# Rebalancing of the slab-quantization schedule across the attention groups, with earlier slab loads and a later output-projection weight split

A Trainium2 kernel in raw Bass, reviewed for correctness before it was run.

## The reference

~~~python
import numpy as np
import jax
import jax.numpy as jnp
def _softmax(x, axis=-1):
    return jax.nn.softmax(x, axis=axis)
def _gelu(x):
    return jax.nn.gelu(x, approximate=True)
def _silu(x):
    return jax.nn.silu(x)
def _sigmoid(x):
    return jax.nn.sigmoid(x)
def _layernorm(x, axis=-1, eps=1e-05):
    m = jnp.mean(x, axis=axis, keepdims=True)
    v = jnp.var(x, axis=axis, keepdims=True)
    return (x - m) / jnp.sqrt(v + eps)
def _scatter_add(tgt, idx, src, axis=0):
    return tgt.at[idx].add(src)
def _segment_sum(src, seg, n):
    return jax.ops.segment_sum(src, seg, n)
kernel_name = 'mk_decoder_preln_d1_seqx_r4_25f238'
def setup_inputs(seed: int=0):
    np.random.seed(seed)
    _w = jnp.asarray
    def _rec_inputs():
        import jax
        import jax.numpy as jnp
        _rk = jax.random.key(seed)
        x = -0.000125 + 0.9999 * jax.random.normal(jax.random.fold_in(_rk, 1), (16, 128, 512), jnp.float32)
        _lenS = 128 - jax.random.randint(jax.random.fold_in(_rk, 7), (16,), 0, max(1, 128 // 4) + 1, jnp.int32)
        _lenS2 = 128 - jax.random.randint(jax.random.fold_in(_rk, 8), (16,), 0, max(1, 128 // 4) + 1, jnp.int32)
        _ctx_2048P = jax.random.normal(jax.random.fold_in(_rk, 11), (16, 16, 512), jnp.float32)
        _ctx_2048c = jax.random.dirichlet(jax.random.fold_in(_rk, 511), 0.3 * jnp.ones((16,), jnp.float32), (16, 128))
        _ctx_2048t = jnp.einsum('bsk,bkd->bsd', _ctx_2048c, _ctx_2048P)
        _ctx_2048t = _ctx_2048t * jax.lax.rsqrt(jnp.mean(jnp.square(_ctx_2048t)) + 1e-12) * 0.953939
        ctx_2048 = -0.000514642 + 1.00011 * (_ctx_2048t + 0.3 * jax.random.normal(jax.random.fold_in(_rk, 611), (16, 128, 512), jnp.float32))
        _validS = jnp.arange(128)[None, :] < _lenS[:, None]
        _validS2 = jnp.arange(128)[None, :] < _lenS2[:, None]
        _causal = jnp.tril(jnp.ones((128, 128), dtype=bool))
        mask_BxS2_bk0 = jnp.logical_not(jnp.broadcast_to(_validS2[:, :], (16, 128)))
        return (x, ctx_2048, mask_BxS2_bk0)
    x, ctx_2048, mask_BxS2_bk0 = _rec_inputs()
    def _L0_attn_setup():
        import jax, jax.numpy as jnp
        import numpy as np
        import math
        B, S, D, H = (4, 512, 512, 16)
        HD = D // H
        def _alibi_slopes(n_heads):
            return jnp.asarray([2.0 ** (-8.0 / n_heads * (h + 1)) for h in range(n_heads)], dtype=jnp.float32)
        key = jax.random.key(seed)
        ks = jax.random.split(key, 10)
        w = lambda k: jax.random.normal(k, (D, D), dtype=jnp.float32) * 0.02
        b = lambda k: jax.random.normal(k, (D,), dtype=jnp.float32) * 0.01
        return {'hidden_states': jax.random.normal(ks[0], (B, S, D), dtype=jnp.float32), 'Wq': w(ks[1]), 'bq': b(ks[2]), 'Wk': w(ks[3]), 'bk': b(ks[4]), 'Wv': w(ks[5]), 'bv': b(ks[6]), 'Wo': w(ks[7]), 'bo': b(ks[8]), 'alibi_slopes': _alibi_slopes(H)}
    _L0_attn_all = _L0_attn_setup()
    _L0_attn_in = {k: v for k, v in _L0_attn_all.items() if k in ('Wq', 'bq', 'Wk', 'bk', 'Wv', 'bv', 'Wo', 'bo', 'alibi_slopes')}
    del _L0_attn_all
    def _L0_xattn_setup():
        import jax, jax.numpy as jnp
        import numpy as np
        key = jax.random.key(seed)
        k1, k2, k3 = jax.random.split(key, 3)
        B, S, D, M = (8, 512, 512, 128)
        hidden_states = jax.random.normal(k1, (B, S, D), dtype=jnp.float32)
        memory_tokens = jax.random.normal(k2, (B, M, D), dtype=jnp.float32)
        memory_mask = jax.random.randint(k3, (B, M), 0, 2).astype(jnp.bool_)
        return {'hidden_states': hidden_states, 'memory_tokens': memory_tokens, 'memory_mask': memory_mask}
    _L0_xattn_all = _L0_xattn_setup()
    _L0_xattn_in = {k: v for k, v in _L0_xattn_all.items() if k in ()}
    del _L0_xattn_all
    def _L0_ffn_setup():
        import jax, jax.numpy as jnp
        import numpy as np
        B, S, H, I = (1, 64, 512, 1536)
        def _quantized_matmul(x, w, scale):
            wq = w.astype(jnp.float8_e4m3fn).astype(x.dtype)
            y = jnp.einsum('bsi,io->bso', x, wq)
            return y * scale
        key = jax.random.key(seed)
        ks = jax.random.split(key, 7)
        return {'x': jax.random.normal(ks[0], (B, S, H), dtype=jnp.float32), 'gate_w': jax.random.normal(ks[1], (H, I), dtype=jnp.float32) * 0.02, 'up_w': jax.random.normal(ks[2], (H, I), dtype=jnp.float32) * 0.02, 'down_w': jax.random.normal(ks[3], (I, H), dtype=jnp.float32) * 0.02, 'gate_scale': jax.random.uniform(ks[4], (I,), dtype=jnp.float32, minval=0.5, maxval=1.5), 'up_scale': jax.random.uniform(ks[5], (I,), dtype=jnp.float32, minval=0.5, maxval=1.5), 'down_scale': jax.random.uniform(ks[6], (H,), dtype=jnp.float32, minval=0.5, maxval=1.5)}
    _L0_ffn_all = _L0_ffn_setup()
    _L0_ffn_in = {k: v for k, v in _L0_ffn_all.items() if k in ('gate_w', 'up_w', 'down_w', 'gate_scale', 'up_scale', 'down_scale')}
    del _L0_ffn_all
    return {'x': x, 'ctx_2048': ctx_2048, 'mask_BxS2_bk0': mask_BxS2_bk0, 'L0_attn_Wq': _L0_attn_in['Wq'], 'L0_attn_bq': _L0_attn_in['bq'], 'L0_attn_Wk': _L0_attn_in['Wk'], 'L0_attn_bk': _L0_attn_in['bk'], 'L0_attn_Wv': _L0_attn_in['Wv'], 'L0_attn_bv': _L0_attn_in['bv'], 'L0_attn_Wo': _L0_attn_in['Wo'], 'L0_attn_bo': _L0_attn_in['bo'], 'L0_attn_alibi_slopes': _L0_attn_in['alibi_slopes'], 'L0_ffn_gate_w': _L0_ffn_in['gate_w'], 'L0_ffn_up_w': _L0_ffn_in['up_w'], 'L0_ffn_down_w': _L0_ffn_in['down_w'], 'L0_ffn_gate_scale': _L0_ffn_in['gate_scale'], 'L0_ffn_up_scale': _L0_ffn_in['up_scale'], 'L0_ffn_down_scale': _L0_ffn_in['down_scale']}
def reference(x, ctx_2048, mask_BxS2_bk0, L0_attn_Wq, L0_attn_bq, L0_attn_Wk, L0_attn_bk, L0_attn_Wv, L0_attn_bv, L0_attn_Wo, L0_attn_bo, L0_attn_alibi_slopes, L0_ffn_gate_w, L0_ffn_up_w, L0_ffn_down_w, L0_ffn_gate_scale, L0_ffn_up_scale, L0_ffn_down_scale):
    import jax
    import jax.numpy as jnp
    def _L0_attn_ref(hidden_states, Wq, bq, Wk, bk, Wv, bv, Wo, bo, alibi_slopes):
        import jax, jax.numpy as jnp
        import numpy as np
        import math
        B, S, D, H = (4, 512, 512, 16)
        HD = D // H
        def _alibi_slopes(n_heads):
            return jnp.asarray([2.0 ** (-8.0 / n_heads * (h + 1)) for h in range(n_heads)], dtype=jnp.float32)
        Bn, t, _ = hidden_states.shape
        split = lambda x: x.reshape(Bn, t, H, HD).transpose(0, 2, 1, 3)
        q = split(hidden_states @ Wq.T + bq)
        k = split(hidden_states @ Wk.T + bk)
        v = split(hidden_states @ Wv.T + bv)
        scores = jnp.einsum('bhsd,bhtd->bhst', q, k)
        pos = jnp.arange(t)
        rel = (pos[None, :] - pos[:, None]).astype(scores.dtype)
        bias = alibi_slopes[:, None, None] * rel
        scores = (scores + bias[None]) / math.sqrt(HD)
        scores = 30.0 * jnp.tanh(scores / 30.0)
        causal = pos[:, None] >= pos[None, :]
        scores = jnp.where(causal[None, None], scores, -jnp.inf)
        probs = jax.nn.softmax(scores, axis=-1)
        ctx = jnp.einsum('bhst,bhtd->bhsd', probs, v)
        ctx = ctx.transpose(0, 2, 1, 3).reshape(Bn, t, D)
        return ctx @ Wo.T + bo
    def _L0_xattn_ref(hidden_states, memory_tokens, memory_mask):
        import jax, jax.numpy as jnp
        import numpy as np
        B, S, D = hidden_states.shape
        scale = 1.0 / jnp.sqrt(jnp.asarray(D, hidden_states.dtype))
        scores = jnp.einsum('bsd,bmd->bsm', hidden_states, memory_tokens) * scale
        neg_inf = jnp.asarray(-1e+30, scores.dtype)
        scores = jnp.where(memory_mask[:, None, :], scores, neg_inf)
        attn = jax.nn.softmax(scores, axis=-1)
        readout = jnp.einsum('bsm,bmd->bsd', attn, memory_tokens)
        valid_b = jnp.any(memory_mask, axis=-1)
        out = jnp.where(valid_b[:, None, None], readout, jnp.zeros_like(readout))
        return out
    def _L0_ffn_ref(x, gate_w, up_w, down_w, gate_scale, up_scale, down_scale):
        import jax, jax.numpy as jnp
        import numpy as np
        B, S, H, I = (1, 64, 512, 1536)
        def _quantized_matmul(x, w, scale):
            wq = w.astype(jnp.float8_e4m3fn).astype(x.dtype)
            y = jnp.einsum('bsi,io->bso', x, wq)
            return y * scale
        gate = jax.nn.silu(_quantized_matmul(x, gate_w, gate_scale))
        up = _quantized_matmul(x, up_w, up_scale)
        fuse = gate * up
        return _quantized_matmul(fuse, down_w, down_scale)
    x = x + _L0_attn_ref(_layernorm(x, axis=-1), L0_attn_Wq, L0_attn_bq, L0_attn_Wk, L0_attn_bk, L0_attn_Wv, L0_attn_bv, L0_attn_Wo, L0_attn_bo, L0_attn_alibi_slopes)
    x = x + _L0_xattn_ref(_layernorm(x, axis=-1), ctx_2048, mask_BxS2_bk0)
    x = x + _L0_ffn_ref(_layernorm(x, axis=-1), L0_ffn_gate_w, L0_ffn_up_w, L0_ffn_down_w, L0_ffn_gate_scale, L0_ffn_up_scale, L0_ffn_down_scale)
    return x
_drawn_inputs = setup_inputs
def setup_inputs(seed=0):
    import zlib
    import numpy as np
    out = dict(_drawn_inputs(seed))
    spreads = {}
    factors = {'L0_attn_Wq': 7.435,
     'L0_attn_bq': 53.141,
     'L0_attn_Wk': 7.128,
     'L0_attn_bk': 64.0,
     'L0_attn_bv': 8.0,
     'L0_attn_bo': 6.472,
     'L0_attn_alibi_slopes': 4.259}
    for name, (base, spread) in spreads.items():
        noise = np.random.default_rng([zlib.crc32(name.encode()), seed]).standard_normal(out[name].shape)
        drawn = base * np.exp(spread * noise) if base else spread * noise
        out[name] = jnp.asarray(drawn.astype(out[name].dtype))
    for name, factor in factors.items():
        out[name] = (out[name] * factor).astype(out[name].dtype)
    return out
~~~

## The kernel before

This version passed the check below.

Parts that the change does not touch are left out, as marked.

~~~python
from contextlib import ExitStack
import concourse.bass as bass
from concourse import mybir
B, S, D, H, F = 16, 128, 512, 16, 1536
HD = D // H
P = 128
KT = D // P
GT = 4
G = B // GT
TG = GT * S
HG = H // 4
FT = F // P
EPS = 1e-5
CAP = 30.0
X_SCALE = float(D) ** -0.5
NEG = 1e30
UNBOUNDED = 3e38
EXPONENT_BITS = 0x7F800000
MIN_NORMAL = 2.0 ** -6
ROUNDER = 1.5 * 2.0 ** 20
OVERFLOWS = 2.0 ** 128 / 464.0
ALU = mybir.AluOpType
ACT = mybir.ActivationFunctionType
AX = mybir.AxisListType
F32 = mybir.dt.float32
F32R = mybir.dt.float32r
U32 = mybir.dt.uint32
I32 = mybir.dt.int32
U8 = mybir.dt.uint8
Q_BANK, K_BANK, S_BANK, C_BANK, E_BANK = 0, 1, 2, 6, 7
T2_BANK, RO_BANK, XS_BANK, PT_BANK = 2, 3, 4, 5
F_BANK = 5
Q_BUFS = 6
SLABS = 3 * FT
GU_SLABS = 2 * FT
PLACES = (4, 5, 10, 11, 0, 1, 6, 7, 2, 3, 8, 9)
DOWN_FIRST = 8
ROUNDED = ((0, 2, 1, 2), (4, 4, 0, 2)) + ((4, 3, 0, 2),) * (G - 2)
FLAGGED = ((0, 0, 1, 1), (4, 5, 0, 2)) + ((3, 5, 0, 2),) * (G - 2)
PREPARED = ((2, 1, 1, 2), (4, 4, 0, 2)) + ((4, 3, 0, 2),) * (G - 2)
FIRST, REST, ALL = slice(0, P), slice(P, D), slice(0, D)
W_PARTS = ((0, FIRST), (1, FIRST), (0, REST), (1, REST), (2, ALL), (3, ALL))
V_PART, WO_PART = 4, 5
def slabs_at(table, g, hg):
    first = sum(map(sum, table[:g])) + sum(table[g][:hg])
    return range(first, first + table[g][hg])
def slabs_after(table):
    return range(sum(map(sum, table)), SLABS)
def build(nc, x, memT, mem, mask, wT, small, bo, gate_w, up_w, down_w, down_s, out):
    quantized = nc.dram_tensor("quantized", [SLABS, P, 512], F32).ap()
    with ExitStack() as ctx:
        def sb(name, shape, dt, where=ctx):
            return where.enter_context(nc.sbuf_tensor(name, shape, dt))
        def sem(name):
            return ctx.enter_context(nc.semaphore(name))
        bank = [ctx.enter_context(nc.psum_tensor(f"bank{n}", [P, 512], F32)) for n in range(8)]
        x_res = sb("x_res", [P, B, D], F32)
        xn2 = sb("xn2", [P, GT, D], F32)
        identity = sb("identity", [P, P], F32)
        bn = [sb(f"bn{n}", [P, GT, 6], F32) for n in range(2)]
        mv = [sb(f"mv{n}", [P, GT, 2], F32) for n in range(2)]
        var_eps = [sb(f"var_eps{n}", [P, GT], F32) for n in range(2)]
        rstd = [sb(f"rstd{n}", [P, GT], F32) for n in range(2)]
        minus_half = sb("minus_half", [P, GT], F32)
        shift = sb("shift", [P, GT], F32)
        bv_hi = sb("bv_hi", [P, KT], F32R)
        bv_lo = sb("bv_lo", [P, KT], F32R)
        small_c = sb("small_c", [P, 4 * HG + 2 * FT], F32)
        bq_c, bk_c, bv_c, slope_p = (small_c[:, n * HG:(n + 1) * HG] for n in range(4))
        gate_c, up_c = (small_c[:, 4 * HG + n * FT:4 * HG + (n + 1) * FT] for n in range(2))
        half_gate = sb("half_gate", [P, FT], F32)
        fuse_c = sb("fuse_c", [P, FT], F32)
        ones = sb("ones", [P, P], F32)
        sums_to = sb("sums_to", [P, GT, HD], F32)
        rec = sb("rec", [P, S], F32)
        flags = sb("flags", [P, GU_SLABS], F32)
        flag = sb("flag", [P, 1], F32)
        valid = sb("valid", [P, GT], F32)
        x_bias = sb("x_bias", [P, 2], F32)
        x_den = sb("x_den", [P, 2], F32)
        x_rec = sb("x_rec", [P, 2], F32)
        x_w = sb("x_w", [P, 2], F32)
        part_i = sb("part_i", [P, 1], I32)
        bits_i = sb("bits_i", [P, 2], I32)
        odd = sb("odd", [P, 2], F32)
# ... lines 86 to 93 left out
        R_WO, R_XT, R_CT, R_END = 12288, 16384, 20480, 24576
# ... lines 95 to 107 left out
        with att:
# ... lines 109 to 116 left out
            ctxT = sb("ctxT", [P, TG], F32, att)
            q_w = sb("q_w", [P, Q_BUFS, 512], F32, att)
            q_m = sb("q_m", [P, 2, 512], F32, att)
            q_j = sb("q_j", [P, 2, 512], F32, att)
# ... lines 121 to 139 left out
        x_group_loaded = [sem(f"x_group_loaded{g}") for g in range(G)]
        raw_loaded = [sem(f"raw_loaded{n}") for n in range(len(W_PARTS))]
        small_loaded, bo_loaded, mask_loaded = sem("small_loaded"), sem("bo_loaded"), sem("mask_loaded")
        first_rstd = sem("first_rstd")
# ... lines 144 to 161 left out
        xs_ready, xs_exped, xs_weight = sem("xs_ready"), sem("xs_exped"), sem("xs_weight")
        q_loaded = [sem(f"q_loaded{n}") for n in range(Q_BUFS)]
        q_stored = [sem(f"q_stored{n}") for n in range(Q_BUFS)]
        q_step, q_prepared, q_sum, q_rounded = sem("q_step"), sem("q_prepared"), sem("q_sum"), sem("q_rounded")
        q_over, q_flag, q_flagged, flag_summed = sem("q_over"), sem("q_flag"), sem("q_flagged"), sem("flag_summed")
# ... lines 167 to 190 left out
        def stored(n):
            return q_stored[n % Q_BUFS], 16 * (n // Q_BUFS + 1)
        def lane_two(g):
            return G - 1 + g
        block = ctx.enter_context(nc.Block())
        @block.tensor
        def _(pe):
# ... lines 198 to 207 left out
            def products(dst, pairs):
                for n, (stationary, moving) in enumerate(pairs):
                    ins = pe.matmul(dst, stationary, moving, start=(n == 0), stop=(n == len(pairs) - 1))
                return ins
            def turn_x(g, i, b):
# ... lines 213 to 215 left out
            def v_proj(g, i, b):
                wait_drained(pe, ("N", g, i))
                if g == 0:
                    pe.wait_ge(w_lo_made, V_PART + 1)
                dst, done = take(("V", g, i), b)
                t = slice(i * S, (i + 1) * S)
# ... lines 222 to 224 left out
            def wo_proj(g, i, b):
                pe.wait_ge(ctx_lo, (g + 1) * HG)
                if g == 0:
                    pe.wait_ge(w_lo_made, WO_PART + 1)
                dst, done = take(("WO", g, i), b)
                t = slice(i * S, (i + 1) * S)
# ... lines 231 to 259 left out
            def scores(g, hg):
                dst = [take(("S", g, hg, j), S_BANK + j) for j in range(4)]
                if g == 0 and hg == 0:
                    pe.wait_ge(bias_made, 2 * HG)
                for j in range(4):
# ... lines 265 to 329 left out
                    products(dst[:], [(gu_w[:, PLACES[f], w, k], part[:, k]) for k in range(KT) for part in x3[g]])\
                        .then_inc(done, 1)
            def turn_x3(g, i, b):
                dst, done = take(("T3", g, i), b)
                pe.wait_ge(xn_ready[1], lane_two(g) * GT + i + 1)
                transposes(dst, xn2[:, i, :]).then_inc(done, 1)
            def down(g, i, b, first=0, last=FT):
                if first == 0:
                    take(("D", g, i), b)
                dst, done = bank[b], filled[b]
                t = slice(i * S, (i + 1) * S)
                for f in range(first, last):
                    if i == 0:
                        pe.wait_ge(f_lo_ready, g * FT + f + 1)
                    if g == 0 and i == 0 and f in (0, DOWN_FIRST):
                        pe.wait_ge(down_loaded if f == 0 else down_late_loaded, 16)
                    for n, part in enumerate((f_hi, f_lo)):
                        ins = pe.matmul(dst[:], part[:, f, t], down_q[:, f], start=(f + n == 0), stop=(f + n == FT))
                if last == FT:
                    ins.then_inc(done, 1)
            def bias_through():
                pe.wait_ge(bv_split, 2)
                pe.wait_ge(w_lo_made, WO_PART + 1)
                dst, done = take(("BO",), PT_BANK)
                products(dst[:], [(part[:, k:k + 1].to_broadcast([P, P]), w[:, k]) for k in range(KT)
                                  for part, w in ((bv_hi, wo_hi), (bv_hi, wo_lo), (bv_lo, wo_hi))]).then_inc(done, 1)
            def flag_sum():
                dst, done = take(("F",), F_BANK)
                pe.wait_ge(flag_summed, 1)
                pe.matmul(dst[:, 0:1], ones[:], flag[:], start=True, stop=True).then_inc(done, 1)
            pe.wait_ge(identity_made, 1)
            for i in range(GT):
                turn_x(0, i, S_BANK + i)
            first_qk("Q")
            first_qk("K")
            for g in range(G):
                scores(g, 0)
                qk_proj("Q", g, 1)
                if g >= 2:
                    cross(g - 2, 2)
                qk_proj("K", g, 1)
                if g >= 2:
                    cross(g - 2, 3)
                for i in range(GT):
                    v_proj(g, i, (C_BANK, E_BANK, Q_BANK, K_BANK)[i])
                    if g == 0 and i == 1:
                        bias_through()
                    if g >= 2 and i != 2:
                        cross(g - 2, (4, 5, None, 6)[i], RO_BANK if i < 3 else Q_BANK)
                context(g, 0)
                scores(g, 1)
                qk_proj("Q", g, 2)
                qk_proj("K", g, 2)
                if g:
                    for i in range(GT):
                        wo_proj(g - 1, i, (C_BANK, E_BANK, Q_BANK, K_BANK)[i])
                context(g, 1)
                scores(g, 2)
                qk_proj("Q", g, 3)
                qk_proj("K", g, 3)
                for i in range(GT):
                    turn_x(g + 1, i, (S_BANK, S_BANK + 1, K_BANK, Q_BANK)[i])
                if g == G - 1:
                    flag_sum()
                context(g, 2)
                scores(g, 3)
                if g < G - 1:
                    qk_proj("Q", g + 1, 0)
                    if g:
                        cross(g - 1, 0)
                    qk_proj("K", g + 1, 0)
                    if g:
                        cross(g - 1, 1)
                    context(g, 3)
            gate_up(0, 0, (0, 1))
            cross(G - 2, 0)
            gate_up(0, 1, (PT_BANK, RO_BANK))
            context(G - 1, 3)
            cross(G - 2, 1)
            for f in range(2, FT):
                pair = ((0, 1), (6, 7))[f % 2]
                gate_up(0, f, pair[::-1] if 4 <= f < 8 else pair)
                if f < 7:
                    cross(G - 2, f)
                else:
                    cross(G - 1, f - 7)
                if 3 <= f < 7:
                    wo_proj(G - 1, f - 3, (6, 0)[f % 2])
            for g in range(G):
                if g:
                    for f in range(FT):
# ... lines 421 to 437 left out
        def _(sp):
            x_t = x.rearrange("b s d -> s b d")
            def weights(n):
                m, cols = W_PARTS[n]
                sp.dma_start(raw[m].rearrange("p (k n) -> p k n", k=KT)[:, :, cols],
                             wT[m].rearrange("(k p) n -> p k n", p=P)[:, :, cols]).then_inc(raw_loaded[n], 16)
            for i in range(GT):
                sp.dma_start(x_res[:, i, :], x_t[:, i, :]).then_inc(x_first_loaded[i], 16)
            sp.dma_start(small_c[:], small).then_inc(small_loaded, 16)
            weights(0)
            weights(1)
            weights(2)
            weights(3)
            weights(V_PART)
            sp.dma_start(bo_b[:], bo.partition_broadcast(P)).then_inc(bo_loaded, 16)
            weights(WO_PART)
            sp.dma_start(mask_u8[:].rearrange("p b s -> p (b s)"), mask.partition_broadcast(P)).then_inc(mask_loaded, 16)
            def load_slab(n):
                if n >= SLABS:
                    return
                dst = q_w[:, n % Q_BUFS, :]
                if n >= Q_BUFS:
                    sp.wait_ge(*stored(n - Q_BUFS))
                    sp.wait_ge(q_over, n - Q_BUFS + 1)
                if n < GU_SLABS:
                    src = (gate_w, up_w)[n % 2].rearrange("(k p) (f m) -> f p k m", p=P, m=P)[n // 2]
                    sp.dma_start(dst.rearrange("p (k m) -> p k m", k=KT), src).then_inc(q_loaded[n % Q_BUFS], 16)
                else:
                    src = down_w.rearrange("(f p) n -> f p n", p=P)[n - GU_SLABS]
                    sp.dma_start(dst, src).then_inc(q_loaded[n % Q_BUFS], 16)
            def store_slab(n):
                wait_rounded(sp, n)
                sp.dma_start(quantized[n], q_w[:, n % Q_BUFS, :]).then_inc(q_stored[n % Q_BUFS], 16)
            def load_memT(g, i):
                if g:
                    wait_filled(sp, ("XS", g - 1, i))
                else:
                    sp.wait_ge(w_lo_made, WO_PART + 1)
                sp.dma_start(memT_sb[:, i], memT[g * GT + i].rearrange("(k p) m -> p k m", p=P)).then_inc(memT_loaded[i], 16)
            def load_mem(g, i):
                if g:
                    wait_filled(sp, ("RO", g - 1, i))
                sp.dma_start(mem_sb[:, i, :], mem[g * GT + i]).then_inc(mem_loaded[i], 16)
            def load_gate_up(f):
                for n in (2 * f, 2 * f + 1):
                    sp.wait_ge(*stored(n))
                sp.dma_start(gu_w[:, PLACES[f]].rearrange("p w k n -> p w (k n)").bitcast(F32),
                             quantized[2 * f:2 * f + 2].rearrange("w p n -> p w n")).then_inc(gu_loaded[f], 16)
            for m in range(G - 1):
                sp.wait_ge(w_lo_made, m + 3)
                sp.dma_start(x_res[:, GT * (m + 1):GT * (m + 2), :], x_t[:, GT * (m + 1):GT * (m + 2), :])\
                    .then_inc(x_group_loaded[m + 1], 16)
            for n in range(Q_BUFS):
                load_slab(n)
            def slab_steps(slabs):
                for n in slabs:
                    store_slab(n)
                    load_slab(n + Q_BUFS)
            for g in range(G):
                for hg in range(HG):
                    slabs = slabs_at(ROUNDED, g, hg)
                    if hg == 0 and g == G - 1:
                        slab_steps(slabs[:2])
                        slabs = slabs[2:]
                        wait_filled(sp, ("V", g, GT - 1))
                        for f in range(4):
                            load_gate_up(f)
                    if hg == (0 if g == G - 1 else 1) and g:
                        for i in range(GT):
                            load_memT(g - 1, i)
                        for i in range(GT):
                            load_mem(g - 1, i)
                    if g == G - 1 and hg == 3:
                        wait_filled(sp, ("K", g, HG - 1))
                        for f in range(4, FT):
                            load_gate_up(f)
                    slab_steps(slabs)
            slab_steps(slabs_after(ROUNDED))
            for i in range(GT):
                load_memT(G - 1, i)
            for i in range(GT):
                load_mem(G - 1, i)
            for n in range(SLABS - Q_BUFS, SLABS):
                sp.wait_ge(*stored(n))
            wait_filled(sp, ("WO", G - 1, GT - 1))
            sp.dma_start(down_q[:, 0:DOWN_FIRST].bitcast(F32),
                         quantized[GU_SLABS:GU_SLABS + DOWN_FIRST].rearrange("f p n -> p f n")).then_inc(down_loaded, 16)
            wait_filled(sp, ("XS", G - 1, GT - 1))
            sp.dma_start(down_c[:], down_s.partition_broadcast(P)).then_inc(down_c_loaded, 16)
            wait_filled(sp, ("U", 0, FT - 1))
            sp.dma_start(down_q[:, DOWN_FIRST:].bitcast(F32),
                         quantized[GU_SLABS + DOWN_FIRST:].rearrange("f p n -> p f n")).then_inc(down_late_loaded, 16)
            for t in range(B):
                sp.wait_ge(y_ready, t + 1)
                sp.dma_start(out[t], y_sb[:, t % 2, :]).then_inc(y_stored[t % 2], 16)
            sp.wait_ge(y_stored[0], 16 * B // 2)
            sp.wait_ge(y_stored[1], 16 * B // 2)
        @block.gpsimd
        def _(pool):
# ... lines 537 to 560 left out
            def causal(g, hg):
                for j in range(4):
                    pool.wait_ge(exped, (g * HG + hg) * 4 + j + 1)
                    pool.affine_select(out=probs[:, j], in_=probs[:, j], compare_op=ALU.is_ge, fill=0.0,
                                       base=0, pattern=[[0, GT], [1, S]], channel_multiplier=-1).then_inc(masked, 1)
            def round_slabs(slabs):
                for n in slabs:
                    w, m = q_w[:, n % Q_BUFS, :], q_m[:, n % 2, :]
                    pool.wait_ge(q_prepared, n + 1)
                    pool.tensor_tensor(w, w, m, ALU.add).then_inc(q_sum, 1)
                    pool.wait_ge(q_sum, n + 1)
                    pool.tensor_tensor(w, w, m, ALU.subtract).then_inc(q_rounded, 1)
            def flag_slabs(slabs):
                for n in slabs:
                    if n >= GU_SLABS:
                        w = q_w[:, n % Q_BUFS, :]
                        pool.wait_ge(q_flag, n + 1)
                        pool.tensor_tensor(w, w, q_j[:, n % 2, :], ALU.add).then_inc(q_flagged, 1)
            def add_bo(g, i):
                pool.wait_ge(xn_ready[0], (g + 1) * GT)
                if g == 0:
                    wait_drained(pool, ("BO",))
                pool.tensor_tensor(token_tile(g, i), token_tile(g, i), bo_b[:], ALU.add).then_inc(bo_added, 1)
            pool.wait_ge(bits_cast, 1)
            pool.tensor_scalar(even[:], odd[:], -1.0, 1.0, ALU.mult, ALU.add).then_inc(slope_step, 1)
            pool.tensor_scalar(minus_odd[:], odd[:, 0:1], -1.0, 1.0, ALU.mult, ALU.mult).then_inc(slope_step, 1)
            for i in range(GT):
                pool.wait_ge(eps_added[0], i + 1)
                pool.tensor_tensor(rstd[0][:, i:i + 1], var_eps[0][:, i:i + 1], minus_half[:, i:i + 1], ALU.pow)\
                    .then_inc(first_rstd, 1)
            pool.wait_ge(small_loaded, 16)
            pool.tensor_scalar(slope_hi[:], slope_p[:], 1.0, 1.0, ALU.mult, ALU.mult).then_inc(slope_step, 1)
            pool.wait_ge(slope_step, 3)
            pool.tensor_tensor(slope_lo[:], slope_p[:], slope_hi[:].bitcast(F32), ALU.subtract).then_inc(slope_step, 1)
            pool.tensor_scalar(slope_part[:], slope_hi[:].bitcast(F32), even[:, 1:2], 1.0, ALU.mult, ALU.mult)\
                .then_inc(slope_step, 1)
            pool.wait_ge(slope_step, 5)
            pool.tensor_scalar(slope_lo[:], slope_lo[:], odd[:, 1:2], 1.0, ALU.mult, ALU.mult).then_inc(slope_step, 1)
            pool.wait_ge(slope_step, 6)
            pool.tensor_tensor(slope_part[:], slope_part[:], slope_lo[:], ALU.add).then_inc(slope_step, 1)
            pool.wait_ge(slope_step, 7)
            pool.tensor_scalar(in_left[:], slope_part[:], odd[:, 0:1], 1.0, ALU.mult, ALU.mult).then_inc(slope_step, 1)
            pool.tensor_scalar(in_right[:], slope_part[:], even[:, 0:1], 1.0, ALU.mult, ALU.mult).then_inc(slope_step, 1)
            for g in range(G):
                slabs = slabs_at(ROUNDED, g, 0)
                if g:
                    round_slabs(slabs[:1])
                causal(g, 0)
                if g:
                    low_part(g - 1, 3)
                    norm_scale(0, g + 1)
                    for i in range(2):
                        add_bo(g, i)
                    round_slabs(slabs[1:])
                else:
                    for i in range(GT):
                        add_bo(g, i)
                    round_slabs(slabs)
                flag_slabs(slabs_at(FLAGGED, g, 0))
                slabs = slabs_at(ROUNDED, g, 1)
                if g:
                    round_slabs(slabs[:1])
                else:
                    norm_scale(0, g + 1)
                causal(g, 1)
                if g == 0:
                    low_part(g, 0)
                    round_slabs(slabs)
                else:
                    for i in range(2, GT):
                        add_bo(g, i)
                    round_slabs(slabs[1:])
                flag_slabs(slabs_at(FLAGGED, g, 1))
                if g:
                    low_part(g, 0)
                if g:
                    norm_scale(1, g - 1)
                slabs = slabs_at(ROUNDED, g, 2)
                if g:
                    round_slabs(slabs[:1])
                causal(g, 2)
                low_part(g, 1)
                round_slabs(slabs[1:] if g else slabs)
                flag_slabs(slabs_at(FLAGGED, g, 2))
                slabs = slabs_at(ROUNDED, g, 3)
                if g:
                    round_slabs(slabs[:1])
                causal(g, 3)
                low_part(g, 2)
                round_slabs(slabs[1:] if g else slabs)
                flag_slabs(slabs_at(FLAGGED, g, 3))
            def ffn_low(g, f):
                pool.wait_ge(f_hi_ready, g * FT + f + 1)
                pool.tensor_tensor(f_lo[:, f, :], fused[:, f % 2, :], f_hi[:, f, :].bitcast(F32),
                                   ALU.subtract).then_inc(f_lo_ready, 1)
            late, flagged = slabs_after(ROUNDED), slabs_after(FLAGGED)
            ffn_low(0, 0)
            low_part(G - 1, 3)
            ffn_low(0, 1)
            round_slabs(late[:1])
            for f in range(2, FT):
                ffn_low(0, f)
                round_slabs(late[f - 1:f])
                flag_slabs(flagged[f - 2:f - 1])
                if f == 6:
# ... lines 666 to 668 left out
            for g in range(1, G):
                for f in range(FT):
                    ffn_low(g, f)
                    if f == 6 and g < G - 1:
                        norm_scale(1, lane_two(g + 1))
        @block.scalar
        def _(act):
            def weight_high(n):
                m, cols = W_PARTS[n]
                act.wait_ge(raw_loaded[n], 16)
                dst = w_hi[:, m] if m < 3 else wo_hi
# ... lines 680 to 706 left out
            def context_high(g, hg):
                if g and hg == 0:
                    wait_filled(act, ("WO", g - 1, GT - 1))
                wait_drained(act, ("C", g, hg))
                act.activation(cT_hi[:, hg, :], ctxT[:], ACT.Copy).then_inc(ctx_hi, 1)
            def flag_slabs(slabs):
                for n in slabs:
                    w, over = q_w[:, n % Q_BUFS, :], q_j[:, n % 2, :]
                    act.wait_ge(q_rounded, n + 1)
                    if n - 2 >= GU_SLABS:
# ... lines 717 to 751 left out
            k_out(0, 0)
            weight_high(V_PART)
            for g in range(G):
                flagged = slabs_at(FLAGGED, g, 0)
                for j in range(4):
                    tanh(g, 0, j)
# ... lines 758 to 769 left out
                else:
                    weight_high(WO_PART)
                for i in range(GT):
                    if i < 3:
                        v_out(g, i)
                        if g >= 2 and i < 2:
                            cross(g - 2, 4 + i)
                        flag_slabs(flagged[i:i + 1 if i < 2 else None])
# ... lines 778 to 787 left out
                else:
                    norm_apply(g + 1)
                flag_slabs(slabs_at(FLAGGED, g, 1))
                if g:
                    context_high(g, 0)
# ... lines 793 to 799 left out
                for i in range(GT):
                    x_high(g + 1, i)
                flag_slabs(slabs_at(FLAGGED, g, 2))
                if g < G - 1:
                    for j in range(4):
# ... lines 805 to 813 left out
                    context_high(g, 2)
                    flag_slabs(slabs_at(FLAGGED, g, 3))
            def x3_high(g):
                for i in range(GT):
# ... lines 818 to 823 left out
            def high(g, f):
                wait_drained(act, ("U", g, f))
                if g == 0 and f == 1:
                    act.wait_ge(bo_added, B)
                if g == 0 and f == 2:
                    wait_filled(act, ("C", G - 1, HG - 1))
                if g == 0 and f == 6:
                    act.wait_ge(ctx_lo, G * HG)
                    for n in range(SLABS - Q_BUFS, SLABS):
                        act.wait_ge(*stored(n))
                if g == 0 and f == FT - 1:
                    wait_filled(act, ("XS", G - 1, GT - 1))
                act.activation(f_hi[:, f, :], fused[:, f % 2, :], ACT.Copy).then_inc(f_hi_ready, 1)
            late = slabs_after(FLAGGED)
            act.wait_ge(fuse_c_made, 3)
            for j in range(4):
# ... lines 840 to 848 left out
            gate(0, 1)
            flag_slabs(slabs_at(FLAGGED, G - 1, 3))
            high(0, 1)
            cross(G - 2, 1)
# ... lines 853 to 873 left out
        def _(dve):
# ... lines 875 to 928 left out
            def cross(g, k):
# ... lines 930 to 942 left out
                if 0 <= k - 1 < GT:
# ... lines 944 to 950 left out
                    dve.tensor_reduce(x_bias[:, n:n + 1], x_sc[:, n, :], AX.X, ALU.max, negate=True)\
                        .then_inc(xs_ready, 1)
            def prepare_slabs(slabs):
                for n in slabs:
                    w, m = q_w[:, n % Q_BUFS, :], q_m[:, n % 2, :]
                    dve.wait_ge(q_loaded[n % Q_BUFS], 16 * (n // Q_BUFS + 1))
                    if n > 1:
                        dve.wait_ge(q_rounded, n - 1)
                    dve.tensor_scalar(m.bitcast(U32), w.bitcast(U32), EXPONENT_BITS, None, ALU.bitwise_and).then_inc(q_step, 1)
                    dve.wait_ge(q_step, n + 1)
                    dve.tensor_scalar(m, m, MIN_NORMAL, ROUNDER, ALU.max, ALU.mult).then_inc(q_prepared, 1)
            def weight_low(n):
                m, cols = W_PARTS[n]
                dve.wait_ge(w_hi_made, n + 1)
                hi, lo = (w_hi[:, m], w_lo[:, m]) if m < 3 else (wo_hi, wo_lo)
                dve.tensor_tensor(lo[:, :, cols], raw[m].rearrange("p (k n) -> p k n", k=KT)[:, :, cols],
                                  hi[:, :, cols].bitcast(F32), ALU.subtract).then_inc(w_lo_made, 1)
            dve.wait_ge(part_made, 1)
            dve.tensor_scalar(bits_i[:, 0:1], part_i[:], 1, None, ALU.bitwise_and).then_inc(bits_made, 1)
            dve.tensor_scalar(bits_i[:, 1:2], part_i[:], 2, 1, ALU.bitwise_and, ALU.logical_shift_right).then_inc(bits_made, 1)
            dve.wait_ge(bits_made, 2)
            dve.tensor_copy(odd[:], bits_i[:]).then_inc(bits_cast, 1)
            def first_shift(i):
                dve.wait_ge(first_rstd, i + 1)
                dve.tensor_scalar(shift[:, i:i + 1], mv[0][:, i, 0:1], rstd[0][:, i:i + 1], -1.0, ALU.mult, ALU.mult)\
                    .then_inc(shift_made, 1)
            for i in range(GT):
                dve.wait_ge(x_first_loaded[i], 16)
                norm_stats(0, 0, i, token_tile(0, i))
                dve.wait_ge(bn_done[0], i + 1)
                dve.bn_aggr(mv[0][:, i, :], bn[0][:, i, :]).then_inc(var_ready[0], 1)
                dve.wait_ge(var_ready[0], i + 1)
                dve.tensor_scalar(var_eps[0][:, i:i + 1], mv[0][:, i, 1:2], EPS, None, ALU.add).then_inc(eps_added[0], 1)
                if 1 <= i < 3:
                    first_shift(i - 1)
            dve.wait_ge(xn_ready[0], 2)
            for i in range(2, GT):
                dve.wait_ge(first_rstd, i + 1)
                dve.tensor_scalar(xn1[:, i, :], token_tile(0, i), mv[0][:, i, 0:1], rstd[0][:, i:i + 1],
                                  ALU.subtract, ALU.mult).then_inc(xn_ready[0], 1)
            x_low(0, 0)
            x_low(0, 1)
            weight_low(0)
            x_low(0, 2)
            x_low(0, 3)
            weight_low(1)
            dve.wait_ge(slope_step, 9)
            dve.wait_ge(place_made, 1)
            for hg in range(HG):
                dve.tensor_scalar(bias_l[:, hg, :], place_n[:], even[:, 0:1], in_left[:, hg:hg + 1], ALU.mult, ALU.add)\
                    .then_inc(bias_made, 1)
                dve.tensor_scalar(bias_r[:, hg, :], place_n[:], minus_odd[:], in_right[:, hg:hg + 1], ALU.mult, ALU.add)\
                    .then_inc(bias_made, 1)
            for n in range(2, len(W_PARTS)):
                weight_low(n)
            dve.wait_ge(small_loaded, 16)
            dve.tensor_scalar(half_gate[:], gate_c[:], 0.5, None, ALU.mult).then_inc(fuse_c_made, 1)
            dve.tensor_tensor(fuse_c[:], gate_c[:], up_c[:], ALU.mult).then_inc(fuse_c_made, 1)
            dve.tensor_copy(bv_hi[:], bv_c[:]).then_inc(bv_split, 1)
            dve.wait_ge(bv_split, 1)
            dve.tensor_tensor(bv_lo[:], bv_c[:], bv_hi[:].bitcast(F32), ALU.subtract).then_inc(bv_split, 1)
            dve.wait_ge(fuse_c_made, 2)
            dve.tensor_scalar(fuse_c[:], fuse_c[:], 0.5, None, ALU.mult).then_inc(fuse_c_made, 1)
            def next_stats(g):
                if g < G:
                    dve.wait_ge(x_group_loaded[g], 16)
                for i in range(GT):
                    norm_stats(0, g, i, token_tile(g % G, i))
                norm_moments(0, g)
            for g in range(G):
                if g:
                    normalize_context(g - 1, 3)
                slabs = slabs_at(PREPARED, g, 0)
                if g >= 2:
                    cross(g - 2, 2)
                    prepare_slabs(slabs[:1])
                    cross(g - 2, 3)
                    prepare_slabs(slabs[1:2])
                    cross(g - 2, 4)
                    prepare_slabs(slabs[2:3])
                    cross(g - 2, 5)
                    prepare_slabs(slabs[3:])
                    cross(g - 2, 6)
                else:
                    if g == 0:
                        next_stats(1)
                        bias_out()
                    prepare_slabs(slabs)
                if g:
                    masks(g - 1)
                normalize_context(g, 0)
                slabs = slabs_at(PREPARED, g, 1)
                if g == 0:
                    norm_apply(0, 1, 1)
                else:
                    norm_shift(g + 1)
                prepare_slabs(slabs[:1])
                if g:
                    wo_out(g - 1, 0)
                    prepare_slabs(slabs[1:2])
                    wo_out(g - 1, 1)
                    prepare_slabs(slabs[2:])
                    wo_out(g - 1, 2)
                    wo_out(g - 1, 3)
                    norm_moments(1, g - 1)
                if g == G - 1:
                    dve.wait_ge(q_flag, GU_SLABS)
                    dve.tensor_reduce(flag[:], flags[:], AX.X, ALU.add).then_inc(flag_summed, 1)
                normalize_context(g, 1)
                if g:
                    norm_apply(1, g - 1, g - 1)
                prepare_slabs(slabs_at(PREPARED, g, 2))
                if g == G - 1:
                    src = wait_filled(dve, ("F",))
                    dve.tensor_tensor(fuse_c[:], fuse_c[:], src[:, 0:1].to_broadcast([P, FT]), ALU.add)\
                        .then_inc(drain_sem(("F",)), 1)
                    wait_drained(dve, ("F",))
                for i in range(GT):
                    x_low(g + 1, i)
                normalize_context(g, 2)
                slabs = slabs_at(PREPARED, g, 3)
                prepare_slabs(slabs[:1])
                if g < G - 1:
                    next_stats(g + 2)
                    if g:
                        cross(g - 1, 1)
                prepare_slabs(slabs[1:])
            def x3_low(g):
                for i in range(GT):
                    b, _ = seat["T3", g, i]
                    dve.wait_ge(x3_hi_ready, (g - 1) * GT + i + 1)
                    dve.tensor_tensor(cT_lo[:, :, i * S:(i + 1) * S], bank[b][:].rearrange("p (k s) -> p k s", k=KT),
                                      cT_hi[:, :, i * S:(i + 1) * S].bitcast(F32), ALU.subtract)\
# ... lines 1084 to 1096 left out
            def y_out(g):
                for i in range(GT):
# ... lines 1099 to 1106 left out
                    dve.tensor_tensor(y_sb[:, t % 2, :], y_sb[:, t % 2, :], token_tile(g, i), ALU.add).then_inc(y_ready, 1)
            late = slabs_after(PREPARED)
            fuse(0, 0)
            fuse(0, 1)
            normalize_context(G - 1, 3)
            cross(G - 2, 1)
            for f in range(2, FT):
# ... lines 1114 to 1118 left out
                if 3 <= f < 7:
                    wo_out(G - 1, f - 3)
                prepare_slabs(late[f - 2:f - 1])
                if f == 6:
                    norm_moments(1, G - 1)
# ... lines 1124 to 1151 left out
def kernel(**inputs):
# ... lines 1153 to 1174 left out
    args = [nc.dram_tensor(k, v.shape, mybir.dt.from_np(v.dtype), kind="ExternalInput").ap()
            for k, v in arrays.items()]
    out = nc.dram_tensor("out", (B, S, D), F32, kind="ExternalOutput").ap()
# ... lines 1178 to 1181 left out
~~~

## The change

The quantization of the 36 FFN weight slabs runs in the gaps of the attention phase, and this version moves more of it into group 0, where the engines have slack, and thins it out in groups 2 and 3. The first six slab loads are issued before the remaining x groups so that the vector engine can start preparing at once. The low part of the Wo weight is computed between the first prepared slabs, and the bias product that needs it moves one V projection later. The three schedule tables keep their totals of 33 rounded, 33 flagged and 34 prepared slabs, so the tail of the kernel is unchanged.

~~~diff
--- before.py
+++ after.py
@@ -34,11 +34,11 @@
 SLABS = 3 * FT
 GU_SLABS = 2 * FT
 PLACES = (4, 5, 10, 11, 0, 1, 6, 7, 2, 3, 8, 9)
 DOWN_FIRST = 8
-ROUNDED = ((0, 2, 1, 2), (4, 4, 0, 2)) + ((4, 3, 0, 2),) * (G - 2)
-FLAGGED = ((0, 0, 1, 1), (4, 5, 0, 2)) + ((3, 5, 0, 2),) * (G - 2)
-PREPARED = ((2, 1, 1, 2), (4, 4, 0, 2)) + ((4, 3, 0, 2),) * (G - 2)
+ROUNDED = ((4, 1, 1, 2), (4, 4, 0, 2), (3, 3, 0, 2), (2, 3, 0, 2))
+FLAGGED = ((2, 1, 1, 2), (4, 5, 0, 2), (2, 5, 0, 2), (2, 4, 0, 1))
+PREPARED = ((4, 2, 1, 2), (4, 4, 0, 2), (3, 3, 0, 2), (2, 3, 0, 2))
 FIRST, REST, ALL = slice(0, P), slice(P, D), slice(0, D)
 W_PARTS = ((0, FIRST), (1, FIRST), (0, REST), (1, REST), (2, ALL), (3, ALL))
 V_PART, WO_PART = 4, 5
 def slabs_at(table, g, hg):
@@ -371,9 +371,9 @@
                 if g >= 2:
                     cross(g - 2, 3)
                 for i in range(GT):
                     v_proj(g, i, (C_BANK, E_BANK, Q_BANK, K_BANK)[i])
-                    if g == 0 and i == 1:
+                    if g == 0 and i == 2:
                         bias_through()
                     if g >= 2 and i != 2:
                         cross(g - 2, (4, 5, None, 6)[i], RO_BANK if i < 3 else Q_BANK)
                 context(g, 0)
@@ -482,14 +482,14 @@
                 for n in (2 * f, 2 * f + 1):
                     sp.wait_ge(*stored(n))
                 sp.dma_start(gu_w[:, PLACES[f]].rearrange("p w k n -> p w (k n)").bitcast(F32),
                              quantized[2 * f:2 * f + 2].rearrange("w p n -> p w n")).then_inc(gu_loaded[f], 16)
+            for n in range(Q_BUFS):
+                load_slab(n)
             for m in range(G - 1):
                 sp.wait_ge(w_lo_made, m + 3)
                 sp.dma_start(x_res[:, GT * (m + 1):GT * (m + 2), :], x_t[:, GT * (m + 1):GT * (m + 2), :])\
                     .then_inc(x_group_loaded[m + 1], 16)
-            for n in range(Q_BUFS):
-                load_slab(n)
             def slab_steps(slabs):
                 for n in slabs:
                     store_slab(n)
                     load_slab(n + Q_BUFS)
@@ -612,11 +612,11 @@
                     for i in range(2):
                         add_bo(g, i)
                     round_slabs(slabs[1:])
                 else:
+                    round_slabs(slabs)
                     for i in range(GT):
                         add_bo(g, i)
-                    round_slabs(slabs)
                 flag_slabs(slabs_at(FLAGGED, g, 0))
                 slabs = slabs_at(ROUNDED, g, 1)
                 if g:
                     round_slabs(slabs[:1])
@@ -1000,9 +1000,9 @@
                 dve.tensor_scalar(bias_l[:, hg, :], place_n[:], even[:, 0:1], in_left[:, hg:hg + 1], ALU.mult, ALU.add)\
                     .then_inc(bias_made, 1)
                 dve.tensor_scalar(bias_r[:, hg, :], place_n[:], minus_odd[:], in_right[:, hg:hg + 1], ALU.mult, ALU.add)\
                     .then_inc(bias_made, 1)
-            for n in range(2, len(W_PARTS)):
+            for n in range(2, V_PART + 1):
                 weight_low(n)
             dve.wait_ge(small_loaded, 16)
             dve.tensor_scalar(half_gate[:], gate_c[:], 0.5, None, ALU.mult).then_inc(fuse_c_made, 1)
             dve.tensor_tensor(fuse_c[:], gate_c[:], up_c[:], ALU.mult).then_inc(fuse_c_made, 1)
@@ -1031,12 +1031,15 @@
                     cross(g - 2, 5)
                     prepare_slabs(slabs[3:])
                     cross(g - 2, 6)
                 else:
+                    prepare_slabs(slabs[:2])
+                    if g == 0:
+                        weight_low(WO_PART)
+                    prepare_slabs(slabs[2:])
                     if g == 0:
                         next_stats(1)
                         bias_out()
-                    prepare_slabs(slabs)
                 if g:
                     masks(g - 1)
                 normalize_context(g, 0)
                 slabs = slabs_at(PREPARED, g, 1)
~~~

## The check

The check is the build for the chip, then a run in the instruction-level simulator with its race detector on. The run must end, and the outputs must be finite and agree with the reference within bounds. The ways it can end:

A. it passes
B. a data race: two accesses to the same memory (SBUF, PSUM or DRAM) that nothing orders, a PSUM bank conflict among them
C. a semaphore race: a wait that different increments can meet, or an increment or clear that is not ordered with a wait and can change what the wait sees
D. deadlock or hang: instructions wait on each other for ever, whether the build finds the cycle, the simulator stops, or the run times out
E. NaN or inf turns up in an output or on the way
F. wrong values: finite, but they differ from the reference by more than the check allows
G. a read of memory that was never written or still holds another tile's data, or an access out of bounds
H. the build refuses the kernel: no space, an operand or instruction that the hardware rules do not allow, or a check of the builder such as low-precision accumulation
I. the chip stops the program with an error

## The review, before the run

**Table totals.** `ROUNDED` gives 8+10+8+7 = 33, `FLAGGED` 6+11+9+7 = 33 and `PREPARED` 9+10+8+7 = 34. The `slabs_after` tails are therefore unchanged. Totals are not enough, though: every range that `slabs_at` returns must be fully consumed by the code at its site.

**Consumers, site by site.**
- Vector, hg 0, g < 2: `slabs[:2]` then `slabs[2:]`, complete.
- Vector, hg 0, g >= 2: `[:1]`, `[1:2]`, `[2:3]`, `[3:]`, complete.
- Vector, hg 2 takes the whole range. Hg 3 takes `[:1]` and `[1:]`, complete.
- Pool: for g = 0 each site takes the whole range. For g > 0 it takes `[:1]` and `[1:]`, complete.
- Scalar, hg 0: `flagged[i:i + 1 if i < 2 else None]` covers any length.
- SP, last group: `slabs[:2]` then an empty rest, complete.
- Vector, hg 1: `prepare_slabs(slabs[:1])` is unconditional, but `slabs[1:2]` and `slabs[2:]` stand under `if g:`. At g = 0 only one slab is prepared.

**The least trusted place is that last site.** The old `PREPARED[0][1]` was 1, so `[:1]` was the whole range. It is now 2, and `slabs_at(PREPARED, 0, 1)` is `range(4, 6)`. Slab 4 is prepared. Slab 5 is not, because no other site covers it: hg 2 starts at `range(6, 7)`.

**Counts.** After slabs 0 to 4, `q_step` and `q_prepared` both stand at 5.
- At g = 0, hg 2, the vector engine takes slab 6. Its load needs `stored(0)` and `q_over` >= 1, and flagging slab 0 supplies the latter.
- Its wait `q_rounded` >= 5 is met by rounding slab 4.
- Its exponent mask then raises `q_step` to 6.
- The next line, `dve.wait_ge(q_step, n + 1)`, asks for 7. Only this engine raises `q_step`, once per prepared slab, so it stops for ever.
- Pool at g = 0, hg 2 rounds slab 5 and waits for `q_prepared` >= 6. The count stays at 5, so Pool stops too.
- `x_low(1, i)` and `normalize_context(0, 2)` lie behind the stuck vector instruction, so later attention work starves. This is the unsatisfiable semaphore wait that the Trainium skill's page on debugging hangs lists first among kernel-level causes.

**Other changes, checked.**
- Early slab loads: for n < 6 `load_slab` has no wait and writes fresh `q_w` buffers. Each has its own `q_loaded` semaphore. No conflict is visible.
- x group loads wait for `w_lo_made` of 3, 4 and 5. `weight_low` up to `V_PART` gives 5 before the loop, so these are met.
- `weight_low(WO_PART)` now follows slabs 0 and 1, which need only their loads. The waits for 6 in `bias_through`, `wo_proj` and `load_memT(0, i)` still guard every visible reader of Wo and reuse of `raw`.
- `bias_through` after V tile 2: `PT_BANK` (5) still goes from the scores of hg 0 to BO to the scores of hg 1. V uses banks 6, 7, 0 and 1, so bank order and drain counts are unchanged.
- Preparing slabs 2 and 3 before `bias_out` needs slabs 0 and 1 rounded, which follows `causal(0, 0)`. That depends on exps of the first scores. The scalar engine's flag of slab 0 adds a dependence on the same mask, which is safe if the exps precede the V drains. That part is not shown, and the opposite order would also be a hang.
- Slab reuse: `q_w` reloads wait for `stored` and `q_over`, and `q_m` reuse waits for `q_rounded`. No race or uninitialised read appears before the stop.
- Shapes, dtypes, allocations and arithmetic are untouched, so a build refusal or wrong values have little to stand on.

Chances: A 2%, B 2%, C 1%, D 92%, E 0.5%, F 1%, G 0.5%, H 0.5%, I 0.5%.

Forecast: D.

## The result

The version deadlocked.

~~~text
DeadlockException: Deadlock detected!
simulate(): machine quiescent with 36 timeline(s) still parked — deadlock:
  core 0 I-3974: parked on SemWait { wait: SyncWait { sync_type: semaphore, id: 195, ant_name: Some("q_over"), wait_mode: sem_ge_imm, wait_value: Some(5), wait_reg: None }, receive_overhead_ns: 0 }
  core 0 I-4360: parked on SemWait { wait: SyncWait { sync_type: semaphore, id: 192, ant_name: Some("q_prepared"), wait_mode: sem_ge_imm, wait_value: Some(6), wait_reg: None }, receive_overhead_ns: 35 }
  core 0 I-4362: parked on DeviceAcquire { device: Engine { engine: Pool, component: WAIT_STAGE }, role: OTHER, parts: DeviceParts { mask: 65535, mode: 0 } }
  core 0 I-4364: parked on DeviceAcquire { device: Engine { engine: Pool, component: WAIT_STAGE }, role: OTHER, parts: DeviceParts { mask: 65535, mode: 0 } }
  core 0 I-4366: parked on DeviceAcquire { device: Engine { engine: Pool, component: WAIT_STAGE }, role: OTHER, parts: DeviceParts { mask: 65535, mode: 0 } }
  core 0 I-4368: parked on DeviceAcquire { device: Engine { engine: Pool, component: WAIT_STAGE }, role: OTHER, parts: DeviceParts { mask: 65535, mode: 0 } }
  core 0 I-4370: parked on DeviceAcquire { device: Engine { engine: Pool, component: WAIT_STAGE }, role: OTHER, parts: DeviceParts { mask: 65535, mode: 0 } }
  core 0 I-4372: parked on DeviceAcquire { device: Engine { engine: Pool, component: WAIT_STAGE }, role: OTHER, parts: DeviceParts { mask: 65535, mode: 0 } }
  core 0 I-4374: parked on DeviceAcquire { device: Engine { engine: Pool, component: WAIT_STAGE }, role: OTHER, parts: DeviceParts { mask: 65535, mode: 0 } }
  core 0 I-4376: parked on DeviceAcquire { device: Engine { engine: Pool, component: WAIT_STAGE }, role: OTHER, parts: DeviceParts { mask: 65535, mode: 0 } }
  core 0 I-4384: parked on DeviceAcquire { device: Engine { engine: Pool, component: ISSUE_QUEUE }, role: OTHER, parts: DeviceParts { mask: 65535, mode: 0 } }
  core 0 I-4927: parked on SemWait { wait: SyncWait { sync_type: semaphore, id: 142, ant_name: Some("filled2"), wait_mode: sem_ge_imm, wait_value: Some(6), wait_reg: None }, receive_overhead_ns: 8 }
  core 0 I-4929: parked on DeviceAcquire { device: Engine { engine: Activation, component: WAIT_STAGE }, role: OTHER, parts: DeviceParts { mask: 65535, mode: 0 } }
  core 0 I-4931: parked on DeviceAcquire { device: Engine { engine: Activation, component: WAIT_STAGE }, role: OTHER, parts: DeviceParts { mask: 65535, mode: 0 } }
  core 0 I-4933: parked on DeviceAcquire { device: Engine { en
~~~

## The repair

A later version passed the same check. Against the failing version:

~~~diff
--- before.py
+++ after.py
@@ -30,19 +30,19 @@
 Q_BANK, K_BANK, S_BANK, C_BANK, E_BANK = 0, 1, 2, 6, 7
 T2_BANK, RO_BANK, XS_BANK, PT_BANK = 2, 3, 4, 5
 F_BANK = 5
 Q_BUFS = 6
 SLABS = 3 * FT
 GU_SLABS = 2 * FT
 PLACES = (4, 5, 10, 11, 0, 1, 6, 7, 2, 3, 8, 9)
 DOWN_FIRST = 8
 ROUNDED = ((4, 1, 1, 2), (4, 4, 0, 2), (3, 3, 0, 2), (2, 3, 0, 2))
-FLAGGED = ((2, 1, 1, 2), (4, 5, 0, 2), (2, 5, 0, 2), (2, 4, 0, 1))
+FLAGGED = ((2, 1, 1, 2), (4, 4, 0, 2), (3, 3, 0, 2), (2, 4, 0, 2))
 PREPARED = ((4, 2, 1, 2), (4, 4, 0, 2), (3, 3, 0, 2), (2, 3, 0, 2))
 FIRST, REST, ALL = slice(0, P), slice(P, D), slice(0, D)
 W_PARTS = ((0, FIRST), (1, FIRST), (0, REST), (1, REST), (2, ALL), (3, ALL))
 V_PART, WO_PART = 4, 5
 def slabs_at(table, g, hg):
     first = sum(map(sum, table[:g])) + sum(table[g][:hg])
     return range(first, first + table[g][hg])
 def slabs_after(table):
     return range(sum(map(sum, table)), SLABS)
@@ -1039,22 +1039,22 @@
                     if g == 0:
                         next_stats(1)
                         bias_out()
                 if g:
                     masks(g - 1)
                 normalize_context(g, 0)
                 slabs = slabs_at(PREPARED, g, 1)
                 if g == 0:
                     norm_apply(0, 1, 1)
+                    prepare_slabs(slabs)
                 else:
                     norm_shift(g + 1)
-                prepare_slabs(slabs[:1])
-                if g:
+                    prepare_slabs(slabs[:1])
                     wo_out(g - 1, 0)
                     prepare_slabs(slabs[1:2])
                     wo_out(g - 1, 1)
                     prepare_slabs(slabs[2:])
                     wo_out(g - 1, 2)
                     wo_out(g - 1, 3)
                     norm_moments(1, g - 1)
                 if g == G - 1:
                     dve.wait_ge(q_flag, GU_SLABS)
~~~

## Which parts matter

Each of these was run through the same check:

- only the part of the repair at lines 39 to 39 (from `FLAGGED = ((2, 1, 1, 2), (4, 5, 0, 2), (2, 5, 0, 2), (2, 4, 0, 1))`) of the failing version: deadlocked, as before
- only the part of the repair at lines 1048 to 1051 (from `else:`) of the failing version: deadlocked, as before

## Why

Two faults, each enough to hang the kernel.

**First fault: slab 5 is never prepared.** The change sets `PREPARED = ((4, 2, 1, 2), ...`, so at g = 0, hg 1 `slabs_at` gives `range(4, 6)`. At that site the vector engine runs `prepare_slabs(slabs[:1])`, while `slabs[1:2]` and `slabs[2:]` stand under `if g:`. Only slab 4 is prepared. The next range starts at slab 6.

In code order:
- **Vector.** At g = 0, hg 2 it takes slab 6. Five slabs plus this mask bring `q_step` to 6, and `dve.wait_ge(q_step, n + 1)` needs 7. Only the vector engine's own later prepares could raise it. This waiter is not in the printed part of the message.
- **Pool.** At g = 0, hg 2 it rounds slab 5 and waits for `q_prepared` 6, but five prepares finished. This is the printed `q_prepared` wait of 6. The Pool instructions in `WAIT_STAGE` and `ISSUE_QUEUE` queue behind it.
- **SP.** After `store_slab(4)` comes `load_slab(10)`, which needs `q_over` 5, so slab 4 must be flagged. `FLAGGED` puts slabs 4 and 5 at g = 0, hg 3. Having passed `load_slab(9)`, SP shows `q_over` had reached 4, so the scalar engine had come at least to its hg 2 flag of slab 3 (the line that raises `q_over` is left out).
- **Scalar.** It waits for `filled2` 6. The visible fills of bank 2 are `turn_x(0, 0, ...)`, scores hg 0, 1 and 2, `turn_x(1, 0, ...)`, then scores hg 3 as the sixth. The fifth tenant is presumably drained by `x_low(g + 1, i)`, which stands behind the stuck vector wait. `take`, `x_low` and `first_qk` are left out, so this link is read from the pattern.

**Second fault: slab 31 is flagged before it is rounded.** Running totals in group 3 are 28, 31, 31, 33 for `ROUNDED` and 28, 32, 32, 33 for `FLAGGED`. So `slabs_at(FLAGGED, 3, 1)` is `range(28, 32)`, but slab 31 is first rounded at hg 3.

- At hg 1 Pool's `flag_slabs` reaches slab 31 and executes `pool.wait_ge(q_flag, n + 1)`, that is 32.
- The scalar engine's `flag_slabs`, for the same slab, first executes `act.wait_ge(q_rounded, n + 1)`, also 32.
- `q_rounded` 32 comes from Pool's `round_slabs(slabs[:1])` at hg 3, later in Pool's own program than the `q_flag` wait.

The two engines wait for each other. The line that raises `q_flag` is left out; it lies in the scalar engine's part by the evidence of its use. The old tables never had a flagged total above the rounded one at any site (31 against 31 at this one).

**The repair.** Two parts do the work:
- `prepare_slabs(slabs)` in the `g == 0` branch prepares slabs 4 and 5. Moving `prepare_slabs(slabs[:1])` into the `else` leaves g > 0 as it was.
- The new `FLAGGED` gives totals 26, 30, 30, 32 in group 3, at most the rounded 28, 31, 31, 33. It also moves one flagged slab to the tail.

The part runs decide that neither suffices alone: the table alone leaves slab 5 unprepared, and the branch alone leaves slab 31. Both remove a wait that nothing could meet, so they cure rather than silence.

**Not settled.** The messages of the part runs are not printed, so the stop in the run of the branch alone is placed at slab 31 by arithmetic. The failing table also had no margin at group 3, hg 0 (28 against 28, where the old had 26), and nothing shows whether that stalls too. The new values in groups 1 and 2 were not tested apart. A smaller table edit, `(2, 3, 0, 2)` for group 3 with the branch fix, would remove the inversion (not run).

## On a chip

By the code the hang would occur on a chip too, since the counts of `q_step`, `q_prepared` and `q_rounded` are fixed by program order and not by timing. The Trainium skill's page "Debugging Trainium Hangs" names an unsatisfiable set of semaphore waits as a usual cause of a kernel hang, and an execute that outlives its timeout is reported as a failure. No chip run is shown.

## The review in hindsight

The letter was right, and so was the cause of the printed message. The step that decided it was asking whether each range from `slabs_at` is consumed whole at its site, which exposed "`slabs[1:2]` and `slabs[2:]` stand under `if g:`" against the new count of 2. The predicted Pool wait for `q_prepared` of 6 is in the message.

There is a real flaw. The review said "Totals are not enough, though: every range that `slabs_at` returns must be fully consumed by the code at its site", and then stopped at consumption. It listed `FLAGGED` as 6+11+9+7 and `ROUNDED` as 8+10+8+7 but never compared running totals site by site. Inside group 3 that comparison gives 32 flagged against 31 rounded after hg 1. `pool.wait_ge(q_flag, n + 1)`, `act.wait_ge(q_rounded, n + 1)` and Pool's order of hg 1 before hg 3 then show a second cycle. The part runs show that fixing only the named place still hangs.

The review also left open whether preparing slabs 2 and 3 before `bias_out` could hang. The repaired version keeps that order and passes, so that order is not what hung.

## What to carry to other kernels

When a schedule table changes, check every slice that consumes it for the new count, above all slices under a condition such as `if g:` that only worked because the old count was 1. Then compare the running totals of the linked tables at every site: a later stage must not be scheduled for an item whose earlier stage comes later in the program of an engine that waits on it. Equal grand totals show neither. After finding one hang, keep looking, since here the kernel still hung with either part of the repair alone.
